# A change to a kernel

A Trainium2 kernel in raw Bass for eight cores. Each change is traced through the code before it is run; then its result is given, and at the end why.

## The inputs

From the reference program:

~~~python
kernel_name = 'mk_vit_tower_d2_tok_img768_r4_a6e4ff'
~~~

The reference program's inputs, by name, type and shape, before any split over the cores:

~~~text
x: float32 [32, 3, 96, 96]
L0_tok_W: float32 [192, 3, 16, 16]
L0_tok_b: float32 [192]
L0_attn_w_qkv: float32 [192, 576]
L0_attn_tab_vk: float32 [30, 16]
L0_attn_tab_hk: float32 [30, 16]
L0_attn_tab_vv: float32 [30, 16]
L0_attn_tab_hv: float32 [30, 16]
L0_attn_w_proj: float32 [192, 192]
L0_attn_b_proj: float32 [192]
L0_ffn_P: float32 [8, 192, 16]
L0_ffn_C: float32 [8, 64, 16]
L0_ffn_W1: float32 [8, 64, 16, 32]
L0_ffn_b1: float32 [8, 64, 32]
L0_ffn_W2: float32 [8, 64, 32, 16]
L0_ffn_b2: float32 [8, 64, 16]
L0_ffn_G1: float32 [128, 64]
L0_ffn_g1b: float32 [64]
L0_ffn_G2: float32 [64, 192]
L0_ffn_g2b: float32 [192]
L1_attn_norm_scale: float32 [192]
L1_attn_norm_bias: float32 [192]
L1_attn_W_attn: float32 [192, 576]
L1_attn_b_attn: float32 [576]
L1_attn_W_proj: float32 [192, 192]
L1_attn_b_proj: float32 [192]
L1_attn_sinks: float32 [12]
L1_attn_rezero: float32 [1]
L1_ffn_w_in: float32 [1024, 192]
L1_ffn_g_in: float32 [192]
L1_ffn_w_out: float32 [192, 512]
L1_ffn_g_out: float32 [512]
~~~

## The kernel

This version passes the check below. Parts that the changes do not touch are left out, as marked.

~~~python
import concourse.bass as bass
from concourse import mybir
from contextlib import ExitStack
F32, BF16 = mybir.dt.float32, mybir.dt.bfloat16
ACT, ALU, AX = mybir.ActivationFunctionType, mybir.AluOpType, mybir.AxisListType
CORES = 8
ALL_IMAGES, SIDE, PATCH = 32, 96, 16
IMAGES = ALL_IMAGES // CORES
GRID = SIDE // PATCH
TOK = GRID * GRID
NT = IMAGES * TOK
PER = 2
GROUPS = IMAGES // PER
GT = PER * TOK
E = 192
EC = E // 2
HEADS, HD = 12, 16
HP = 32
HG = HEADS // 4
QW = 64
NTW = (IMAGES - 1) * TOK + QW
PK = 3 * PATCH * PATCH // 128
ROWS, COLS = 7, 5
S_, R_, M_, H_, TOPK, G_ = 8, 16, 64, 32, 4, 64
# ... lines 25 to 28 left out
W1_COLS = M_ * H_ + S_ * M_ * H_ // (S_ * R_)
EBLK = M_ // 32
# ... lines 31 to 34 left out
W_PARTS, Z_PARTS = (0, 1, 0, 1, 0, 2), (0, 0, 1, 1, 2, 0)
PRODUCTS = len(W_PARTS)
BIAS_ROW = R_ * PRODUCTS
STACK = BIAS_ROW + 3
MAIN, QUAD = 128, 32
LEFT = NT - MAIN
HALVES = 2
HH = S_ // HALVES
VH = HH + 1
W1_CHUNKS = 4
W_CHUNKS, W_CHUNK, W_FROM, W_AT = 4, 512, 6, 10
def spread(ap, axis, n):
    ap = ap.unsqueeze(axis)
    shape = list(ap.shape)
    shape[axis] = n
# ... lines 50 to 52 left out
def images(ap):
    return ap.rearrange("p (b t) -> p b t", t=TOK)
def out_quadrant(j):
    return 2 * (j % 2) + j // 2
def position_classes(ap):
    v = images(ap)
# ... lines 59 to 64 stand in the diff
        self.nc, self.ps, self.banks, self.ident, self.src, self.xnT = nc, ps, banks, ident, src, xnT
        self.scale, self.bias = scale, bias
        self.stats, self.mean_var = sb(f"{tag}_stats", [GT, GROUPS, 6]), sb(f"{tag}_mean_var", [GT, GROUPS, 2])
        self.rstd, self.xn = sb(f"{tag}_rstd", [GT, GROUPS]), sb(f"{tag}_xn", [GT, GROUPS, E])
        self.steps, self.rooted, self.inverted, self.normed = (sem(f"{tag}_{n}") for n in
                                                               ("steps", "rooted", "inverted", "normed"))
        self.turned, self.copied = sem(f"{tag}_turned"), sem(f"{tag}_copied")
    def token_stats(self, dve, ready, p):
        dve.wait_ge(ready, p + 1)
        self.nc.vector.bn_stats(self.stats[:, p, :], self.src[:, p, :]).then_inc(self.steps, 1)
    def token_mean_var(self, dve, p):
        dve.wait_ge(self.steps, 2 * p + 1)
        self.nc.vector.bn_aggr(self.mean_var[:, p, :], self.stats[:, p, :]).then_inc(self.steps, 1)
    def normalise(self, dve, p):
# ... lines 79 to 81 left out
        self.nc.vector.tensor_scalar(self.xn[:, p, :], self.src[:, p, :], self.mean_var[:, p, 0:1],
                                     self.rstd[:, p:p + 1], ALU.subtract, ALU.mult).then_inc(self.normed, 1)
    def vector(self, dve, ready, make):
# ... lines 85 to 88 left out
        dve.wait_ge(self.steps, 2)
# ... lines 90 to 100 left out
    def scalar_roots(self, act):
        for p in range(GROUPS):
            act.wait_ge(self.steps, 2 * p + 2)
# ... lines 104 to 113 left out
    def scalar(self, act, p):
        act.wait_ge(self.turned, p + 1)
        turned = self.turned_rows(p)
        if self.scale is None:
            self.nc.scalar.copy(self.xnT[0:EC, :, group(p)], turned).then_inc(self.copied, 1)
# ... lines 119 to 129 left out
    def await_tokens(self, eng):
        eng.wait_ge(self.copied, GROUPS)
class Attention:
    BANK = (0, 4)
    def __init__(self, nc, tag, sem, sb, ps, ident, QT, KT, va, UT, start, sinks=None):
        self.nc, self.ps, self.ident, self.QT, self.KT, self.va, self.UT = nc, ps, ident, QT, KT, va, UT
# ... lines 136 to 141 left out
        self.steps, self.exp_ready = sem(f"{tag}_softmax_steps"), sem(f"{tag}_exp")
# ... lines 143 to 145 left out
        self.n = 0
    def gpsimd(self, pool):
        for p in range(GROUPS):
# ... lines 149 to 157 stand in the diff
                for j in range(4):
# ... lines 159 to 165 stand in the diff
        for n in range(HEADS // 2):
            pair = self.probs[p][:, n * 128:(n + 1) * 128]
            out = self.ps[:, self.BANK[p] + n // 4, n % 4 * 128:(n % 4 + 1) * 128]
            last = self.nc.tensor.transpose(out, pair, self.ident[:, :])
# ... lines 170 to 192 left out
    def shift(self, dve, p):
        nc, top = self.nc, self.top[:, p, :]
        dve.wait_ge(self.scored, p + 1)
        nc.vector.reduce_max(self.by_head(top), self.scores_of(p), AX.X).then_inc(self.steps, 1)
        self.n += 1
        dve.wait_ge(self.steps, self.n)
        if self.sinks is not None:
            nc.vector.tensor_tensor(top, top, self.sinks[:, :], ALU.max).then_inc(self.steps, 1)
            self.n += 1
            dve.wait_ge(self.steps, self.n)
# ... lines 203 to 233 left out
    def copy_turned(self, eng, copy, p, half):
        eng.wait_ge(self.turned, 2 * p + half + 1)
        first, last = 4 * half, (4, HEADS // 2)[half]
        copy(self.pt[p][:, first:last, :].rearrange("k n q -> k (n q)"),
             self.ps[:, self.BANK[p] + half, 0:(last - first) * 128]).then_inc(self.turned_copied, 1)
    def copy_sums(self, eng, copy, p, half):
        eng.wait_ge(self.summed, p + 1)
        rows = slice(64 * half, 64 * (half + 1))
        copy(self.UT[rows, :, group(p)], self.ps[rows, self.BANK[p] + 2 + half, 0:HG * GT].rearrange(
            "f (g q) -> f g q", g=HG)).then_inc(self.sums_copied, 1)
    def vector(self, dve, values_copied, sums_alone=False):
        copy = self.nc.vector.tensor_copy
# ... lines 246 to 254 left out
    def scalar(self, act, copy_values, meanwhile=None, sums_alone=False):
        copy = self.nc.scalar.copy
# ... lines 257 to 268 left out
    def await_sums(self, eng, p):
        eng.wait_ge(self.sums_copied, 2 * p + 2)
def free_size(shape):
    n = 1
    for k in shape[1:]:
        n *= k
# ... lines 275 to 284 stand in the diff
    "w2": ("W2",),
    "ffn": ("gb_in", "gb_out", "w_in", "w_out"),
    "attention1": ("wq1", "wk1", "wv1", "rope_q", "rope_k", "fold", "mask1", "sinks", "norm_scale", "norm_bias", "wp1",
                   "bp1", "rezero"),
}
X_LOADS = [(0, 1), (1, 2), (2, 4), (4, PK)]
EARLY_PACKS = ("w1", "qkv0", "places0", "keys0", "sums0")
def program(nc, ins, shapes, ins_types, out):
    with ExitStack() as ctx:
        def sem(name):
            return ctx.enter_context(nc.semaphore(name))
        def allocator(stack):
            return lambda name, shape, dt=F32: stack.enter_context(nc.sbuf_tensor(name, shape, dt))
        sb, opening, closing = allocator(ctx), ExitStack(), ExitStack()
        early, late = allocator(opening), allocator(closing)
        ps = ctx.enter_context(nc.psum_tensor("banks", [128, 8, 512], F32))
        held, tiles, loaded = {}, {}, {}
        def hold(pack, sb):
            members = PACKS[pack]
            loaded[pack], tiles[pack] = sem(f"loaded_{pack}"), []
            for dt, tail in ((F32, "f"), (BF16, "b")):
                names = [n for n in members if ins_types[n] == dt]
                if names:
# ... lines 308 to 311 left out
                    for n in names:
                        shape, size = shapes[n], free_size(shapes[n])
# ... lines 314 to 320 left out
        def load(eng, pack):
            for tile, src in tiles[pack]:
                eng.dma_start(tile[:], src).then_inc(loaded[pack], 16)
        def await_pack(eng, pack):
            eng.wait_ge(loaded[pack], 16 * len(tiles[pack]))
        for pack in PACKS:
            if pack not in EARLY_PACKS:
                hold(pack, sb)
        ident = held["ident"]
# ... lines 330 to 337 left out
        sums_cleared, w_measured = sem("w_sums_cleared"), sem("w_measured")
        w_scaled, w_rounded = sem("w_scaled"), sem("w_rounded")
        zeros, zeros_ready = sb("zeros", [128, 512], BF16), sem("zeros_ready")
# ... lines 341 to 349 stand in the diff
        z_parts = [sb(f"z_part{n}", [128, NT], BF16) for n in range(3)]
        z_stack = sb("z_parts_by_row", [STACK, S_, NT], BF16)
        z_ones, z_done, z_ready = sem("z_bias_rows"), sem("z_product"), sem("z_ready")
# ... lines 353 to 357 left out
        best_ready, wanted_ready, e_centred = sem("best_ready"), sem("wanted_ready"), sem("expert_scores_centred")
        marked_ready, e_exp, weighed = sem("scores_marked_ready"), sem("expert_exp_ready"), sem("experts_weighed")
        best_centred, best_exp_ready = sem("best_centred"), sem("best_exp_ready")
        share_steps, e_shared = sem("share_steps"), sem("expert_exp_shared")
        w_cut = [sem(f"weight_parts_cut{h}") for h in range(HALVES)]
# ... lines 363 to 368 left out
        norm1 = LayerNorm(nc, "ln1", sem, sb, ps, (3, 4), ident, held["eps"][0:GT, 0:1], h1, xnT1)
        for pack in EARLY_PACKS:
            if pack != "w1":
                hold(pack, early)
        emb = early("x_and_tok_w", [128, PK, NT + E])
# ... lines 374 to 380 stand in the diff
        q0_done, k0_done, v0_done = sem("q0_product"), sem("k0_product"), sem("v0_product")
        base_ready, k0_ready, v0_ready = sem("q0_scaled"), sem("k0_ready"), sem("v0_ready")
        q0_classed, q0_ready = sem("q0_classed"), sem("q0_ready")
        o0_classed, o0_ready, out0_done = sem("o0_classed"), sem("o0_ready"), sem("out0_product")
        h1_ready, h2_ready, h3_ready = sem("h1_ready"), sem("h2_ready"), sem("h3_ready")
        hold("w1", early)
# ... lines 387 to 393 stand in the diff
        sc, marked = late("expert_scores", [128, HALVES, VH, W]), late("scores_marked", [128, HALVES, VH, W])
        best, wanted = late("best", [128, HALVES, VH, 8]), late("wanted", [128, HALVES, VH, 8])
        ex, best_exp = late("expert_exp", [128, HALVES, VH, M_]), late("best_exp", [128, HALVES, VH, TOPK])
        total = late("exp_total", [128, HALVES, VH])
        w_rest = late("weight_rest", [128, HALVES, VH * M_])
        w_parts = late("weight_parts", [128, HALVES, VH * EBLK, 3, 32], BF16)
# ... lines 400 to 403 left out
        norm2 = LayerNorm(nc, "ln2", sem, late, ps, (3, 4), ident, held["eps"][0:GT, 0:1], h2, xnT2[:, :, 0:NT], held["norm_scale"],
                          held["norm_bias"])
        attn1 = Attention(nc, "a1", sem, late, ps, ident, QT1, KT1, va1, UT1,
# ... lines 407 to 429 left out
        up_done, silu_ready, y_ready, y_squared = (sem("f_up_product"), sem("f_silu"), sem("f_y_ready"),
                                                   sem("f_y_squared"))
        y_steps, y_quantised, y_turned, y_copied = (sem("f_y_steps"), sem("f_y_quantised"), sem("f_y_turned"),
                                                    sem("f_y_copied"))
        down_done, res_ready, stored = sem("f_down_product"), sem("result_ready"), sem("result_stored")
        def head_columns(bank, rows=128):
            return ps[0:rows, bank, 0:HG * NT]
        def unit(u):
            half, rest = divmod(u, HU)
            row, rest = divmod(rest, EBLK * HH)
            blk, j = divmod(rest, HH)
            return half, j, row + 8 * blk, row
# ... lines 442 to 451 left out
        def turned_parts(bank):
            return ps[0:96, bank, :].bitcast(BF16)[:, 0:VH * MAIN].rearrange("m (j t) -> m j t", t=MAIN)
# ... lines 454 to 458 left out
        def stay_warm(n, bank):
            for _ in range(n):
                nc.tensor.matmul(ps[:, bank, :], zeros[:, 0:128], zeros[:, :], start=True, stop=True)
# ... lines 462 to 473 left out
        def cut_weights(eng, ops, h):
            parts, left = w_parts[:, h, :, :, :], by_block(w_rest[:, h, :])
            eng.wait_ge(weighed, h + 1)
            ops.tensor_copy(parts[:, :, 0, :], weights_flat(h)).then_inc(w_cut[h], 1)
            eng.wait_ge(w_cut[h], 1)
            ops.tensor_tensor(left, weights_flat(h), parts[:, :, 0, :], ALU.subtract).then_inc(w_cut[h], 1)
            eng.wait_ge(w_cut[h], 2)
            ops.tensor_copy(parts[:, :, 1, :], left).then_inc(w_cut[h], 1)
            eng.wait_ge(w_cut[h], 3)
            ops.tensor_tensor(parts[:, :, 2, :], left, parts[:, :, 1, :], ALU.subtract).then_inc(w_cut[h], 1)
        def preload(function, column):
            nc.scalar.activation(act_junk[0:1, column:column + 1], zeros[0:1, 0:1], function)
# ... lines 486 to 518 stand in the diff
                for p in range(GROUPS):
# ... lines 520 to 526 stand in the diff
                stay_warm(5, 7)
                both = 2
                for k, p in ([(k, p) for k in range(both) for p in range(GROUPS)]
                             + [(k, p) for p in range(GROUPS) for k in range(both, PK)]):
                    for n, (lo, hi) in enumerate(X_LOADS):
                        if lo == k and p == 0:
                            pe.wait_ge(emb_loaded[n], 16)
                    last = nc.tensor.matmul(ps[0:GT, p, 0:E], emb[:, k, group(p)], emb[:, k, NT:NT + E],
# ... lines 535 to 544 stand in the diff
                for bank, w, done in ((4, "wq0", q0_done), (5, "wk0", k0_done)):
                    for g in range(HG):
                        for a in range(2):
                            last = nc.tensor.matmul(ps[0:held[w].shape[3], bank, g * NT:(g + 1) * NT], held[w][:, a, g, :],
                                                    xnT0[:, a, 0:NT], start=a == 0, stop=a == 1)
                    last.then_inc(done, 1)
                def values(xnT, w, done):
                    for b in range(IMAGES):
                        for odd in range(2):
                            for a in range(2):
                                last = nc.tensor.matmul(
                                    ps[QW * odd:QW * (odd + 1), VBANK, VCOL + b * EC:VCOL + (b + 1) * EC], xnT[:, a, b * TOK:b * TOK + QW],
                                    w[:, a, odd * EC:(odd + 1) * EC], start=a == 0, stop=a == 1)
                    last.then_inc(done, 1)
                def by_classes(matrices, src, bank, done):
                    out = head_columns(bank, matrices.shape[2])
                    for n, (cols, to) in enumerate(zip(position_classes(src), position_classes(out))):
                        last = nc.tensor.matmul(to, matrices[:, n, :], cols, start=n == 0, stop=n == CLASSES - 1,
# ... lines 563 to 576 stand in the diff
                    attn0.turn(pe, p)
                    stay_warm(2, attn0.sums_bank(p))
                    pe.wait_ge(v0_ready, 1)
                    attn0.weighted_sums(pe, p)
                    stay_warm((4, 2)[p], (0, 5)[p])
                await_pack(pe, "sums0")
                for p in range(GROUPS):
                    attn0.await_sums(pe, p)
# ... lines 585 to 594 left out
                await_pack(pe, "choice")
# ... lines 596 to 607 left out
                for h in range(HALVES):
                    nc.tensor.matmul(ps[:, SBANK[h], 0:HALF], zT[:, 0:MAIN], held["C"][:, h * HALF:(h + 1) * HALF],
                                     start=True, stop=True)
                    for j in range(HH):
                        last = nc.tensor.matmul(ps[QUAD * j:QUAD * (j + 1), SBANK[h], HALF:HALF + M_], zT[:, MAIN:MAIN + QUAD],
                                                held["C"][:, (HH * h + j) * M_:(HH * h + j + 1) * M_], start=True, stop=True)
# ... lines 614 to 634 stand in the diff
                    for odd in range(2):
                        for q in range(S_ // 2):
                            rows = slice(QUAD * q, QUAD * (q + 1))
                            last = nc.tensor.matmul(ps[0:BIAS_ROW, q, odd * NT:(odd + 1) * NT],
# ... lines 639 to 646 stand in the diff
                    if t >= 3:
                        pe.wait_ge(gelu_done, t - 2)
                    for u in triple(t):
# ... lines 650 to 681 left out
                def second(c4):
                    first_unit = 4 * c4
                    half = first_unit // HU
                    to = ps[:, 7, half * NT:(half + 1) * NT]
# ... lines 686 to 691 left out
                    for u in range(first_unit, first_unit + 4):
                        _, j, _, _ = unit(u)
                        last = nc.tensor.matmul(to[HP * j:HP * j + R_, :], held["W2"][:, u * R_:(u + 1) * R_],
                                                hidden[:, at_unit(u):at_unit(u) + NT], start=False,
                                                stop=u % HU >= HU - 4, skip_group_check=True)
                    last.then_inc(y_done, 1)
# ... lines 698 to 704 stand in the diff
                await_pack(pe, "experts")
                await_pack(pe, "w2")
                for i in range(SEXTETS):
# ... lines 708 to 732 left out
                await_pack(pe, "attention1")
# ... lines 734 to 742 left out
                nc.tensor.matmul(head_columns(4), held["fold"][:, :], k1_roped[:, :], start=True, stop=True).then_inc(
# ... lines 744 to 772 left out
                for p in range(GROUPS):
                    pe.wait_ge(x_copied, p + 1)
                    for n in (1, 0):
                        for a in range(2):
# ... lines 777 to 783 stand in the diff
                        last = nc.tensor.transpose(bank_bf16(128, 2 + p, 4 * GT)[:, a * GT:(a + 1) * GT],
                                                   yq[:, p, a * 128:(a + 1) * 128], held["identb"][0:GT, 0:GT])
                    last.then_inc(y_turned, 1)
                    pe.wait_ge(y_copied, p + 1)
                    for a in range(4):
                        last = nc.tensor.matmul(ps[0:GT, p, 0:E], yqT[p][:, a * GT:(a + 1) * GT], w_q[1][:, a, :],
                                                start=a == 0, stop=a == 3)
# ... lines 791 to 796 stand in the diff
                norm0.scalar_roots(act)
# ... lines 798 to 806 stand in the diff
                    nc.scalar.copy(va[:, :, :, 0:HD], ps[:, VBANK, VCOL:VCOL + IMAGES * EC].rearrange(
                        "k (b h d) -> k b h d", b=IMAGES, d=HD)).then_inc(ready, 1)
                def values0():
# ... lines 810 to 813 left out
                nc.scalar.copy(OT0[0:32, :, :].rearrange("f g t -> f (g t)"), head_columns(0)[0:32, :]).then_inc(o0_ready, 1)
                preload(ACT.Sqrt, 7)
                norm1.scalar_roots(act)
                for p in range(GROUPS):
# ... lines 818 to 828 stand in the diff
                    act.wait_ge(e_centred, h + 1)
                    nc.scalar.activation(ex[:, h, :, :], ex[:, h, :, :], ACT.Exp).then_inc(e_exp, 1)
                    if h == 0:
                        act.wait_ge(z_stacked, 1)
                        nc.scalar.copy(z_stack[0:BIAS_ROW, :, :].rearrange("k (q s) t -> k q (s t)", s=2),
                                       ps[0:BIAS_ROW, 0:S_ // 2, 0:2 * NT]).then_inc(z_copied, 1)
                preload(ACT.Gelu_apprx_tanh, 1)
                for t in range(TRIPLES):
# ... lines 837 to 842 left out
                    if t == W_FROM:
                        await_pack(act, "ffn")
                        act.wait_ge(sums_cleared, 2)
                    if t >= W_FROM and (t - W_FROM) % 2 == 0 and (t - W_FROM) // 2 < len(WEIGHT_CHUNKS):
                        k, c = WEIGHT_CHUNKS[(t - W_FROM) // 2]
                        flat = held[("w_in", "w_out")[k]].rearrange("p a n -> p (a n)")
                        cols = slice(c * W_CHUNK, min((c + 1) * W_CHUNK, flat.shape[1]))
                        nc.scalar.activation(w_q[k][:, :, :].rearrange("p a n -> p (a n)")[:, cols], flat[:, cols], ACT.Abs,
                                             accum_out=w_sums[0:flat.shape[0], k, c:c + 1]).then_inc(w_measured, 1)
# ... lines 852 to 855 left out
                await_pack(act, "attention1")
# ... lines 857 to 860 left out
                nc.scalar.copy(KT1[:, :], head_columns(4)).then_inc(k1_ready, 1)
# ... lines 862 to 869 left out
                def copy_x(p):
                    act.wait_ge(x_turned, p + 1)
                    nc.scalar.copy(xqT[p][:, :], bank_bf16(EC, 2 + p, 2 * GT)).then_inc(x_copied, 1)
# ... lines 873 to 877 left out
                def squares(p):
                    act.wait_ge(y_ready, p + 1)
# ... lines 880 to 890 left out
                                     scale=1.0 / FF).then_inc(y_rooted, 1)
                for p in range(GROUPS):
                    act.wait_ge(y_turned, p + 1)
# ... lines 894 to 899 stand in the diff
                def embedded(p):
                    dve.wait_ge(tok_done, p + 1)
# ... lines 902 to 913 stand in the diff
                    o0_ready, 1)
                dve.wait_ge(hb0_ready, 1)
                def attended(p):
                    dve.wait_ge(out0_done, p + 1)
                    nc.vector.tensor_tensor(h1[:, p, :], ps[0:GT, 1 + p, 0:E], hb0[:, p, :], ALU.add).then_inc(h1_ready, 1)
                norm1.vector(dve, h1_ready, attended)
                nc.vector.memset(sc[:, :, :, M_:W], SENTINEL).then_inc(sentinels, 1)
# ... lines 921 to 930 left out
                def find_best(h):
                    dve.wait_ge(e_copied, h + 1)
# ... lines 933 to 938 stand in the diff
                    nc.vector.tensor_copy(wanted[:, h, :, 0:TOPK], best[:, h, :, 0:TOPK]).then_inc(wanted_ready, 1)
                def mark(h):
                    dve.wait_ge(wanted_ready, h + 1)
                    for s in range(VH):
                        last = nc.vector.match_replace(marked[:, h, s, :], wanted[:, h, s, :], sc[:, h, s, :], 2 * TAKEN)
                    last.then_inc(marked_ready, 1)
                def shares(h):
                    dve.wait_ge(best_exp_ready, h + 1)
                    nc.vector.reduce_sum(total[:, h, :], best_exp[:, h, :, :], AX.X).then_inc(share_steps, 1)
                    dve.wait_ge(share_steps, 2 * h + 1)
                    nc.vector.reciprocal(total[:, h, :], total[:, h, :]).then_inc(share_steps, 1)
                def weigh(h):
                    dve.wait_ge(e_shared, h + 1)
                    dve.wait_ge(marked_ready, h + 1)
                    nc.vector.scalar_tensor_tensor(ex[:, h, :, :], marked[:, h, :, 0:M_], TAKEN, ex[:, h, :, :],
                                                   ALU.is_lt, ALU.mult).then_inc(weighed, 1)
                def copy_weights(h):
                    dve.wait_ge(g_turned, h + 1)
                    bank = pair_of_half(h)
                    to = g_stack[:, EBLK * HH * h:EBLK * HH * (h + 1), :]
                    for blk in range(EBLK):
                        parts, own = turned_parts(bank + blk), to[:, HH * blk:HH * (blk + 1), :]
                        nc.vector.tensor_copy(own[:, :, 0:MAIN], parts[:, 0:HH, :])
                        last = nc.vector.tensor_copy(own[:, :, MAIN:NT], parts[:, HH, :].rearrange(
                            "m (j t) -> m j t", t=QUAD)[:, :, 0:LEFT])
                    last.then_inc(g_copied, 1)
                    for q in range(HH // 2):
# ... lines 966 to 980 stand in the diff
                    units = sextet(i)
                    wide = (len(units) // 3 if len(units) > 3 else 1, min(len(units), 3) * NT)
# ... lines 983 to 992 left out
                    if i == W_AT + 2:
                        dve.wait_ge(w_scaled, 3)
                        nc.vector.reciprocal(w_inv[:, :], w_step[:, :]).then_inc(w_scaled, 1)
                        nc.vector.tensor_scalar(w_unit[:, :], w_step[:, :], 1.0 / 127.0, None, ALU.mult).then_inc(w_scaled, 1)
                    own = hidden[:, at_unit(6 * i):at_unit(6 * i) + len(units) * NT].rearrange("p (b n) -> p b n", b=wide[0])
                    nc.vector.tensor_tensor(own, own, ps[:, pair_of_sextet(i):pair_of_sextet(i) + wide[0], 0:wide[1]],
                                            ALU.mult).then_inc(mult_done, 1)
# ... lines 1000 to 1003 left out
                def expert_layer_added(p):
                    dve.wait_ge(g2_done, p + 1)
                    nc.vector.tensor_tensor(h2[:, p, :], ps[0:GT, 1 + p, 0:E], hb1[:, p, :], ALU.add).then_inc(
# ... lines 1007 to 1010 left out
                await_pack(dve, "attention1")
                dve.wait_ge(k1_done, 1)
                nc.vector.tensor_tensor(images(k1_roped[:, :]), images(head_columns(5)),
                                        spread(held["rope_k"][:, :], 1, HG * IMAGES), ALU.mult).then_inc(k1_parts, 1)
                dve.wait_ge(q1_done, 1)
                nc.vector.tensor_tensor(images(QT1[:, :]), images(head_columns(6)),
                                        spread(held["rope_q"][:, :], 1, HG * IMAGES), ALU.mult).then_inc(q1_ready, 1)
# ... lines 1018 to 1093 left out
            def _(pool):
# ... lines 1095 to 1098 left out
                def add_bias(dst, src, ready, bias, done):
                    pool.wait_ge(ready, GROUPS)
                    nc.gpsimd.tensor_tensor(dst[:, :, :], src[:, :, :], spread(bias, 1, GROUPS), ALU.add).then_inc(
                        done, 1)
                nc.gpsimd.memset(zT[:, NT:MAIN + QUAD], 0.0).then_inc(z_padded, 1)
                await_pack(pool, "w1")
                W1 = held["W1"]
# ... lines 1106 to 1109 left out
                await_pack(pool, "places0")
                nc.gpsimd.tensor_copy(va0[:, :, :, :].rearrange("k b h d -> k (b h) d"),
                                      spread(held["v_start0"], 1, IMAGES * HEADS // 2)).then_inc(va0_started, 1)
# ... lines 1113 to 1124 left out
                await_pack(pool, "sums0")
                add_bias(hb0, h0, h0_ready, held["bp0"][:, :], hb0_ready)
                def centre(h):
                    pool.wait_ge(e_copied, h + 1)
                    pool.wait_ge(best_ready, h + 1)
                    nc.gpsimd.tensor_tensor(ex[:, h, :, :], sc[:, h, :, 0:M_], spread(best[:, h, :, 0], 2, M_),
                                            ALU.subtract).then_inc(e_centred, 1)
                def share_out(h):
                    pool.wait_ge(e_exp, h + 1)
                    pool.wait_ge(share_steps, 2 * h + 2)
# ... lines 1135 to 1142 stand in the diff
                add_bias(hb1, h1, h1_ready, held["g2b"][:, :], hb1_ready)
                nc.gpsimd.memset(xnT2[:, :, :], 1.0).then_inc(pads1, 1)
                nc.gpsimd.memset(va1[:, :, :, :], 0.0).then_inc(pads1, 1)
                attn1.gpsimd(pool)
                await_pack(pool, "attention1")
                nc.gpsimd.tensor_scalar(scaled_bias[:, :], held["bp1"][:, :], held["rezero"][0:GT, :], None,
                                        ALU.mult).then_inc(scaled_bias_ready, 1)
                pool.wait_ge(w_scaled, 4)
                for k, w in enumerate((held["w_in"], held["w_out"])):
                    nc.gpsimd.tensor_scalar(w, w, w_inv[0:w.shape[0], k:k + 1], ROUND, ALU.mult, ALU.add).then_inc(
# ... lines 1153 to 1159 left out
                pool.wait_ge(y_ready, 1)
                nc.gpsimd.tensor_tensor(yg[:, 0, :], y[:, 0, :], held["gb_out"][0:GT, :], ALU.mult).then_inc(y0_gained, 1)
def laid_out(x, x_own, np, bf16):
# ... lines 1163 to 1174 left out
    def rows(w):
# ... lines 1176 to 1191 left out
    R0, C0, MAXREL = HD, HD + ROWS + 1, 14
# ... lines 1193 to 1197 left out
    def classes(tab_v, tab_h, value_side):
        m = z(CLASSES, 4, HP, 4, HP)
        def fill(n, tab, count, base, k):
            idx = [0 if k == count or j == count else min(max(j - k, -MAXREL), MAXREL) + MAXREL + 1
                   for j in range(count + 1)]
            for h in range(4):
                if value_side:
                    m[n, h, base:base + count + 1, h, :HD] = tab[idx]
                else:
                    m[n, h, :HD, h, base:base + count + 1] = tab[idx].T
        for k in range(ROWS):
            fill(k, tab_v, ROWS, R0, k)
        for k in range(COLS):
            fill(ROWS + k, tab_h, COLS, C0, k)
        fill(CLASSES - 1, tab_v, ROWS, R0, ROWS)
        fill(CLASSES - 1, tab_h, COLS, C0, COLS)
        for n in (*range(ROWS), CLASSES - 1):
            for h in range(4):
# ... lines 1216 to 1222 stand in the diff
        v0[:, t, R0 + (ROWS if t == 0 else (t - 1) // COLS)] = 1
        v0[:, t, C0 + (COLS if t == 0 else (t - 1) % COLS)] = 1
    out["v_start0"] = v0.reshape(128, HP)
    out["ident"] = np.eye(128, dtype=f)
    out["identb"] = np.eye(128, dtype=f).astype(bf16)
    out["P"] = rows(a["L0_ffn_P"].transpose(1, 0, 2).reshape(E, S_ * R_))
    C = z(S_, R_, S_, M_)
    b2 = z(2, M_, S_ // 2, 4, HP)
    for s in range(S_):
        C[s, :, s, :] = a["L0_ffn_C"][s].T
# ... lines 1233 to 1239 stand in the diff
    zsel = z(4, 2, R_, 2, 3, R_, PRODUCTS)
    for k, n in enumerate(Z_PARTS):
        for odd in range(2):
            zsel[:, odd, range(R_), odd, n, range(R_), k] = 1
# ... lines 1244 to 1291 left out
    for pack, names in PACKS.items():
# ... lines 1293 to 1325 left out
~~~

## The check

Each version is built for the chip and then run in the instruction-level simulator with its race detector on. The run must end, and the outputs must be finite and agree with the reference within bounds. A version can fail by a data race, a semaphore race, a deadlock, NaN or inf, wrong values, a read of memory that it has not written, or a refusal by the build. The simulator fills memory that was never written with NaN and refuses most reads of bytes that still belong to an earlier tile.

## Change 1, to the kernel above

~~~diff
--- before.py
+++ after.py
@@ -59,6 +59,7 @@
     grid = v[:, :, 1:TOK].rearrange("p b (r c) -> p b r c", c=COLS)
     return ([grid[:, :, r, :] for r in range(ROWS)] + [grid[:, :, :, c] for c in range(COLS)] + [v[:, :, 0:1]])
 CLASSES = ROWS + COLS + 1
+KEY_SLOTS = ROWS + 1
 class LayerNorm:
     def __init__(self, nc, tag, sem, sb, ps, banks, ident, eps, src, xnT, scale=None, bias=None):
         self.eps = eps
@@ -149,9 +150,10 @@
             self.nc.gpsimd.memset(self.probs[p][:, :].rearrange("q (h x) -> q h x", x=QW)[:, :, TOK:QW],
                                   0.0).then_inc(self.cleared, 1)
     def scores(self, pe, p):
-        for j in range(4):
-            self.nc.tensor.matmul(self.ps[:, self.BANK[p] + j, 0:HG * TOK], self.start[0], self.start[1], start=True,
-                                  stop=False, skip_group_check=True)
+        if self.start is not None:
+            for j in range(4):
+                self.nc.tensor.matmul(self.ps[:, self.BANK[p] + j, 0:HG * TOK], self.start[0], self.start[1], start=True,
+                                      stop=False, skip_group_check=True)
         for g in range(HG):
             for bb in range(PER):
                 at = g * NT + (p * PER + bb) * TOK
@@ -159,7 +161,7 @@
                     last = self.nc.tensor.matmul(
                         self.ps[QW * bb:QW * bb + TOK, self.BANK[p] + j, g * TOK:(g + 1) * TOK],
                         self.QT[HP * j:HP * (j + 1), at:at + TOK], self.KT[HP * j:HP * (j + 1), at:at + TOK],
-                        start=False, stop=True, skip_group_check=True)
+                        start=self.start is None, stop=True, skip_group_check=True)
         last.then_inc(self.scored, 1)
     def turn(self, pe, p):
         pe.wait_ge(self.probs_ready, p + 1)
@@ -275,10 +277,10 @@
     return n
 PACKS = {
     "first": ("tok_b", "ident", "eps"),
-    "w1": ("W1",),
     "qkv0": ("wq0", "wk0", "wv0"),
     "places0": ("kconst", "v_start0"),
     "keys0": ("key_classes",),
+    "w1": ("W1",),
     "sums0": ("value_classes", "wp0", "bp0"),
     "choice": ("P", "C", "identb", "zsel"),
     "experts": ("sel", "b2", "G1", "g1b", "G2", "g2b"),
@@ -341,9 +343,6 @@
         act_junk = sb("act_junk", [1, 9])
         w_stack = sb("w1_parts_by_row", [STACK, S_, M_ * H_], BF16)
         w1_cut, w1_stacked = sem("w1_cut"), sem("w1_parts_stacked")
-        w1_parts_out = [sem(f"w1_part{n}_out") for n in range(3)]
-        scratch_w1 = nc.dram_tensor("scratch_w1", (3, S_ * R_, M_ * H_), BF16, kind="Internal").ap()
-        scratch_b1 = nc.dram_tensor("scratch_b1", (3, 128, W1_COLS - M_ * H_), BF16, kind="Internal").ap()
         xnT1 = sb("xnT1", [EC, 2, NT])
         zT, z_rest = sb("zT", [128, MAIN + QUAD]), sb("z_rest", [128, NT])
         z_padded = sem("z_padded")
@@ -374,7 +373,7 @@
         emb_loaded = [sem(f"loaded_embedding{k}") for k in range(len(X_LOADS))]
         tok_done, h0_ready = sem("tok_done"), sem("h0_ready")
         xnT0 = early("xnT0", [EC, 2, NTW])
-        base, QT0, KT0 = early("q0_scaled", [HEADS // HG * HD, HG * NT]), early("QT0", [128, HG * NT]), early("KT0", [128, HG * NT])
+        base, QT0, KT0 = early("q0_scaled", [128, HG * NT]), early("QT0", [128, HG * NT]), early("KT0", [128, HG * NT])
         va0, va0_started = early("va0", [128, IMAGES, HEADS // 2, HP]), sem("va0_started")
         UT0, OT0 = early("UT0", [128, HG, NT]), early("OT0", [HEADS // HG * HD, HG, NT])
         pads0, pads1 = sem("pads0_cleared"), sem("pads1_cleared")
@@ -387,7 +386,7 @@
         w1_parts = [early(f"w1_part{n}", [128, W1_COLS], BF16) for n in range(3)]
         norm0 = LayerNorm(nc, "ln0", sem, early, ps, (2, 3), ident, held["eps"][0:GT, 0:1], h0, xnT0[:, :, 0:NT])
         attn0 = Attention(nc, "a0", sem, early, ps, ident, QT0, KT0, va0, UT0,
-                          (zeros[:, 0:128], zeros[:, 0:HG * TOK]))
+                          None)
         opening.close()
         ctx.enter_context(closing)
         W = M_ + TOPK
@@ -486,33 +485,28 @@
         VBANK, VCOL = Attention.BANK[1] + 3, 512 - IMAGES * EC
         def bank_bf16(rows, bank, width):
             return ps[0:rows, bank, :].bitcast(BF16)[:, 0:width]
+        def load_x(eng, k):
+            lo, hi = X_LOADS[k]
+            eng.dma_start(emb[:, lo:hi, :], ins["emb"][:, lo:hi, :]).then_inc(emb_loaded[k], 16)
         with nc.Block() as block:
             @block.sync
             def _(sp):
-                for k, (lo, hi) in enumerate(X_LOADS):
-                    sp.dma_start(emb[:, lo:hi, :], ins["emb"][:, lo:hi, :]).then_inc(emb_loaded[k], 16)
-                for pack in PACKS:
-                    if pack not in ("experts", "w2", "ffn", "attention1"):
-                        load(sp, pack)
-                def part_out(n):
+                load_x(sp, 0)
+                load_x(sp, 2)
+                load(sp, "first")
+                for pack in ("places0", "keys0", "w1", "sums0", "choice"):
+                    load(sp, pack)
+                def part_stacked(n):
                     sp.wait_ge(w1_cut, (1, 3, 4)[n])
-                    sp.dma_start(scratch_w1[n], w1_parts[n][:, 0:M_ * H_]).then_inc(w1_parts_out[n], 16)
-                    sp.dma_start(scratch_b1[n], w1_parts[n][:, M_ * H_:W1_COLS]).then_inc(w1_parts_out[n], 16)
-                def part_stacked(n):
-                    sp.wait_ge(w1_parts_out[n], 2 * 16)
                     for k, part in enumerate(W_PARTS):
                         if part == n:
                             sp.dma_start(w_stack[k:BIAS_ROW:PRODUCTS, :, :],
-                                         scratch_w1[n].rearrange("(s r) n -> r s n", r=R_)).then_inc(w1_stacked, 16)
-                part_out(0)
+                                         w1_parts[n][:, 0:M_ * H_]).then_inc(w1_stacked, 16)
+                    sp.dma_start(w_stack[BIAS_ROW + n:BIAS_ROW + n + 1, :, :],
+                                 w1_parts[n][:, M_ * H_:W1_COLS]).then_inc(w1_stacked, 16)
+                for n in range(3):
+                    part_stacked(n)
                 load(sp, "experts")
-                part_stacked(0)
-                part_out(1)
-                part_stacked(1)
-                part_out(2)
-                part_stacked(2)
-                sp.dma_start(w_stack[BIAS_ROW:STACK, :, :].rearrange("n s c -> n (s c)"),
-                             scratch_b1.rearrange("n p c -> n (p c)")).then_inc(w1_stacked, 16)
                 load(sp, "w2")
                 load(sp, "ffn")
                 load(sp, "attention1")
@@ -520,7 +514,7 @@
                     sp.wait_ge(res_ready, p + 1)
                     sp.dma_start(out[group(p), :], res[:, p, :]).then_inc(stored, 16)
                 sp.wait_ge(stored, GROUPS * 16)
-                sp.wait_ge(w1_stacked, 16 * (PRODUCTS + 1))
+                sp.wait_ge(w1_stacked, 16 * (PRODUCTS + 3))
             @block.tensor
             def _(pe):
                 pe.wait_ge(zeros_ready, 1)
@@ -535,10 +529,17 @@
                                             start=k == 0, stop=k == PK - 1)
                     if k == PK - 1:
                         last.then_inc(tok_done, 1)
+                    elif p == GROUPS - 1 and k < both or p == 0 and k == 3:
+                        stay_warm(3, 7)
+                stay_warm(4, 7)
+                pe.wait_ge(h0_ready, 1)
+                stay_warm(4, 7)
+                pe.wait_ge(norm0.steps, 4)
+                stay_warm(4, 7)
                 await_pack(pe, "first")
-                stay_warm(6, 7)
                 for p in range(GROUPS):
                     norm0.tensor(pe, p)
+                stay_warm(2, 7)
                 await_pack(pe, "qkv0")
                 pe.wait_ge(pads0, 1)
                 norm0.await_tokens(pe)
@@ -563,14 +564,23 @@
                                                 skip_group_check=True)
                     last.then_inc(done, 1)
                 await_pack(pe, "keys0")
-                pe.wait_ge(base_ready, 1)
-                by_classes(held["key_classes"], base[:, :], 6, q0_classed)
-                stay_warm(3, 7)
+                pe.wait_ge(base_ready, 2)
+                cols, to = position_classes(base[:, :]), [position_classes(head_columns(bank)) for bank in (6, 7)]
+                sides = ([*range(ROWS), CLASSES - 1], [*range(ROWS, CLASSES)])
+                for i in range(KEY_SLOTS):
+                    for side, rows in enumerate((slice(0, 64), slice(64, 128))):
+                        if i < len(sides[side]):
+                            n = sides[side][i]
+                            last = nc.tensor.matmul(to[side][n], held["key_classes"][rows, i, :], cols[n][rows],
+                                                    start=i == 0, stop=i == len(sides[side]) - 1, skip_group_check=True)
+                last.then_inc(q0_classed, 1)
+                stay_warm(3, 2)
                 pe.wait_ge(k0_ready, 1)
+                pe.wait_ge(q0_ready, 1)
+                attn0.scores(pe, 0)
                 pe.wait_ge(q0_ready, 2)
-                attn0.scores(pe, 0)
+                attn0.scores(pe, 1)
                 values(xnT0, held["wv0"], v0_done)
-                attn0.scores(pe, 1)
                 pe.wait_ge(attn0.shifted, 1)
                 stay_warm(2, attn0.BANK[0] + 3)
                 for p in range(GROUPS):
@@ -614,21 +624,21 @@
                     last.then_inc(e_scored, 1)
                 def turn_weights(h):
                     bank = pair_of_half(h)
-                    pe.wait_ge(w_cut[h], 4)
-                    for blk in range(EBLK):
-                        def parts(s):
-                            return w_parts[:, h, EBLK * s + blk, :, :].rearrange("t k m -> t (k m)")
-                        to = turned_parts(bank + blk)
-                        for j in range(VH):
-                            nc.tensor.transpose(to[:, j, :], parts(j), held["identb"][:, :])
+                    pe.wait_ge(weighed, h + 1)
                     for q in range(HH // 2):
                         to = turned_weights(bank + q)
                         nc.tensor.transpose(to[:, 0:MAIN], ex[:, h, 2 * q:2 * q + 2, :].rearrange("t s m -> t (s m)"),
                                             ident[:, :])
                         for odd in range(2):
                             j = 2 * q + odd
-                            last = nc.tensor.matmul(to[M_ * odd:M_ * (odd + 1), MAIN:NT], ex[:, h, HH, :],
-                                                    ident[:, QUAD * j:QUAD * j + LEFT], start=True, stop=True)
+                            nc.tensor.matmul(to[M_ * odd:M_ * (odd + 1), MAIN:NT], ex[:, h, HH, :],
+                                             ident[:, QUAD * j:QUAD * j + LEFT], start=True, stop=True)
+                    pe.wait_ge(w_cut[h], 4)
+                    for blk in range(EBLK):
+                        to = turned_parts(bank + blk)
+                        for j in range(VH):
+                            parts = w_parts[:, h, EBLK * j + blk, :, :].rearrange("t k m -> t (k m)")
+                            last = nc.tensor.transpose(to[:, j, :], parts, held["identb"][:, :])
                     last.then_inc(g_turned, 1)
                 for n in range(3):
                     pe.wait_ge(z_cut, (1, 3, 4)[n])
@@ -639,8 +649,10 @@
                                                     held["zsel"][rows, odd, n, :], z_parts[n][rows, :],
                                                     start=n == 0 and odd == 0, stop=n == 2, skip_group_check=True)
                 last.then_inc(z_stacked, 1)
-                stay_warm(9, 4)
-                pe.wait_ge(w1_stacked, 16 * (PRODUCTS + 1))
+                stay_warm(4, 4)
+                pe.wait_ge(best_ready, 1)
+                stay_warm(4, 4)
+                pe.wait_ge(w1_stacked, 16 * (PRODUCTS + 3))
                 pe.wait_ge(z_ones, 1)
                 pe.wait_ge(z_copied, 1)
                 def first(t):
@@ -698,7 +710,10 @@
                 ahead, chunks = 5, 0
                 for t in range(3):
                     first(t)
-                stay_warm(10, 6)
+                pe.wait_ge(share_steps, 2)
+                stay_warm(5, 6)
+                pe.wait_ge(weighed, 1)
+                stay_warm(4, 6)
                 turn_weights(0)
                 for t in range(3, ahead):
                     first(t)
@@ -777,7 +792,11 @@
                             last = nc.tensor.matmul(ps[0:GT, 4 + 2 * p + n, :], xqT[p][:, a * GT:(a + 1) * GT],
                                                     w_q[0][:, a, n * FF:(n + 1) * FF], start=a == 0, stop=a == 1)
                         last.then_inc(up_done, 1)
-                stay_warm(20, 3)
+                stay_warm(12, 3)
+                pe.wait_ge(y_ready, 1)
+                stay_warm(8, 3)
+                pe.wait_ge(y_steps, 2)
+                stay_warm(4, 3)
                 for p in range(GROUPS):
                     pe.wait_ge(y_quantised, p + 1)
                     for a in range(4):
@@ -791,6 +810,9 @@
                     last.then_inc(down_done, 1)
             @block.scalar
             def _(act):
+                load_x(act, 1)
+                load_x(act, 3)
+                load(act, "qkv0")
                 act.wait_ge(zeros_ready, 1)
                 preload(ACT.Sqrt, 0)
                 await_pack(act, "first")
@@ -798,9 +820,7 @@
                 for p in range(GROUPS):
                     norm0.scalar(act, p)
                 act.wait_ge(q0_done, 1)
-                nc.scalar.mul(base[:, :], head_columns(4, HEADS // HG * HD), HD ** -0.5).then_inc(base_ready, 1)
-                act.wait_ge(q0_classed, 1)
-                nc.scalar.copy(QT0[0:64, :], ps[0:64, 6, 0:HG * NT]).then_inc(q0_ready, 1)
+                nc.scalar.mul(base[0:64, :], head_columns(4, HEADS // HG * HD), HD ** -0.5).then_inc(base_ready, 1)
                 def copy_values(attn, va, done, ready):
                     act.wait_ge(done, 1)
                     act.wait_ge(attn.scored, 2)
@@ -818,11 +838,11 @@
                     norm1.scalar(act, p)
                 act.wait_ge(z_done, 1)
                 nc.scalar.copy(zT[:, 0:NT], ps[:, 5, 0:NT]).then_inc(z_ready, 1)
-                preload(ACT.Exp, 8)
                 for h in range(HALVES):
                     act.wait_ge(e_scored, h + 1)
                     nc.scalar.copy(sc[:, h, :, 0:M_], ps[:, SBANK[h], 0:VH * M_].rearrange(
                         "t (s m) -> t s m", s=VH)).then_inc(e_copied, 1)
+                preload(ACT.Exp, 8)
                 for h in range(HALVES):
                     act.wait_ge(best_centred, h + 1)
                     nc.scalar.activation(best_exp[:, h, :, :], best_exp[:, h, :, :], ACT.Exp).then_inc(best_exp_ready, 1)
@@ -894,6 +914,7 @@
                     nc.scalar.copy(yqT[p][:, :], bank_bf16(128, 2 + p, 4 * GT)).then_inc(y_copied, 1)
             @block.vector
             def _(dve):
+                nc.vector.memset(ps[:, :, 0:HG * TOK], 0.0)
                 nc.vector.memset(zeros[:, :], 0.0).then_inc(zeros_ready, 1)
                 nc.vector.memset(z_stack[BIAS_ROW:STACK, :, :], 1.0).then_inc(z_ones, 1)
                 await_pack(dve, "first")
@@ -902,12 +923,19 @@
                     nc.vector.tensor_tensor(h0[:, p, :], ps[0:GT, p, 0:E], held["tok_b"][:, :], ALU.add).then_inc(
                         h0_ready, 1)
                 norm0.vector_one_by_one(dve, h0_ready, embedded)
+                dve.wait_ge(q0_done, 1)
+                nc.vector.tensor_scalar(base[64:128, :], head_columns(4, HEADS // HG * HD), HD ** -0.5, None,
+                                        ALU.mult).then_inc(base_ready, 1)
                 await_pack(dve, "places0")
                 dve.wait_ge(k0_done, 1)
                 nc.vector.tensor_tensor(images(KT0[:, :]), images(head_columns(5)),
                                         spread(held["kconst"][:, :], 1, HG * IMAGES), ALU.add).then_inc(k0_ready, 1)
                 dve.wait_ge(q0_classed, 1)
-                nc.vector.tensor_copy(QT0[64:128, :], ps[64:128, 6, 0:HG * NT]).then_inc(q0_ready, 1)
+                for p in range(GROUPS):
+                    def of_group(ap):
+                        return ap.rearrange("f (g b t) -> f g b t", g=HG, t=TOK)[:, :, PER * p:PER * (p + 1), :]
+                    nc.vector.tensor_tensor(of_group(QT0[:, :]), of_group(head_columns(6)), of_group(head_columns(7)),
+                                            ALU.add).then_inc(q0_ready, 1)
                 attn0.vector(dve, v0_ready)
                 dve.wait_ge(o0_classed, 1)
                 nc.vector.tensor_copy(OT0[32:64, :, :].rearrange("f g t -> f (g t)"), head_columns(0)[32:64, :]).then_inc(
@@ -933,6 +961,7 @@
                     for s in range(VH):
                         last = nc.vector.max(best[:, h, s, :], sc[:, h, s, 0:M_])
                     last.then_inc(best_ready, 1)
+                def centre_best(h):
                     dve.wait_ge(best_ready, h + 1)
                     nc.vector.tensor_tensor(best_exp[:, h, :, :], best[:, h, :, 0:TOPK],
                                             spread(best[:, h, :, 0], 2, TOPK), ALU.subtract).then_inc(best_centred, 1)
@@ -966,15 +995,17 @@
                         last = nc.vector.tensor_copy(wt[:, 2 * h + q, :], turned_weights(bank + q))
                     last.then_inc(wt_copied, 1)
                 find_best(0)
+                centre_best(0)
                 mark(0)
+                find_best(1)
                 shares(0)
-                find_best(1)
+                centre_best(1)
                 weigh(0)
                 cut_weights(dve, nc.vector, 0)
                 mark(1)
+                copy_weights(0)
                 shares(1)
                 weigh(1)
-                copy_weights(0)
                 for i in range(SEXTETS):
                     if i == ROUTE1:
                         copy_weights(1)
@@ -1135,8 +1166,8 @@
                     nc.gpsimd.tensor_tensor(ex[:, h, :, :], ex[:, h, :, :], spread(total[:, h, :], 2, M_),
                                             ALU.mult).then_inc(e_shared, 1)
                 centre(0)
+                centre(1)
                 share_out(0)
-                centre(1)
                 share_out(1)
                 cut_weights(pool, nc.gpsimd, 1)
                 await_pack(pool, "experts")
@@ -1216,7 +1247,12 @@
                 m[n, h, range(HD), h, range(HD)] = 1
         m = m[:, :, :, :, :HD] if value_side else m[:, :, :HD]
         return m.reshape(CLASSES, m.shape[1] * m.shape[2], -1).transpose(1, 0, 2)
-    out["key_classes"] = classes(a["L0_attn_tab_vk"], a["L0_attn_tab_hk"], False)
+    keys, halves = classes(a["L0_attn_tab_vk"], a["L0_attn_tab_hk"], False), z(2, 64, KEY_SLOTS, 4, HP)
+    halves[0, :, 0:ROWS] = keys[:, 0:ROWS].reshape(64, ROWS, 4, HP)
+    halves[1, :, 0:COLS] = keys[:, ROWS:ROWS + COLS].reshape(64, COLS, 4, HP)
+    halves[0, :, ROWS, :, :C0] = keys[:, CLASSES - 1].reshape(64, 4, HP)[:, :, :C0]
+    halves[1, :, COLS, :, C0:] = keys[:, CLASSES - 1].reshape(64, 4, HP)[:, :, C0:]
+    out["key_classes"] = halves.reshape(128, KEY_SLOTS, 128)
     out["value_classes"] = classes(a["L0_attn_tab_vv"], a["L0_attn_tab_hv"], True)
     v0 = z(2, QW, HP)
     for t in range(TOK):
@@ -1233,7 +1269,7 @@
         b2[s % 2, :, s // 2, s % 4, :R_] = a["L0_ffn_b2"][s]
     out["C"] = C.reshape(128, S_ * M_)
     out["b2"] = b2.reshape(128, S_ // 2, 128)
-    out["W1"] = np.concatenate([a["L0_ffn_W1"].transpose(0, 2, 1, 3).reshape(S_ * R_, M_ * H_),
+    out["W1"] = np.concatenate([a["L0_ffn_W1"].transpose(2, 0, 1, 3).reshape(R_ * S_, M_ * H_),
                                 a["L0_ffn_b1"].reshape(S_ * R_, -1)], axis=1)
     w2 = a["L0_ffn_W2"].reshape(HALVES, HH, EBLK, CH // EBLK, 128, R_)
     out["W2"] = w2.transpose(4, 0, 3, 2, 1, 5).reshape(128, -1)
~~~

### Trace

1. Hunks in order.
 - `KEY_SLOTS = 8`; `scores` skips the zero matmuls if `start is None` and uses `start=True`.
 - `w1` is issued later; the DRAM scratches and `w1_parts_out` go.
 - `base` grows from 64 to 128 partitions; attn0 gets `None`.
 - SP: split x loads, and direct SBUF-to-SBUF `part_stacked`; the `w1_stacked` total becomes 16*9.
 - PE: more `stay_warm` and waits; key classes go to banks 6 and 7; `values` moves after both scores; `turn_weights` is reordered.
 - ACT: DMAs, a half `base`, no QT0 copy, a later Exp preload.
 - DVE: PSUM memset, the other half of `base`, a QT0 add by group, split `centre_best`, reordered routing.
 - Pool: `centre(1)` earlier.
 - Host: `key_classes` [128, 8, 128], W1 rows as (r s).

2. Scores without a zero start. TOK = 36, HG = 3, so a bank holds 108 columns on rows 0..35 and 64..99. Each (g, bb, j) writes its own block once. By the Trainium skill's PSUM page, `first_mm` clears bits and not data, so a later `start=True` in the bank loses nothing. Are rows 36..63 and 100..127 unwritten? `nc.vector.memset(ps[:, :, 0:HG * TOK], 0.0)` fills all eight banks, and later writers leave finite values. The memset has no increment, but the following `zeros` memset on the same in-order engine carries `zeros_ready`, which PE awaits before its first matmul. Closed.

3. W1 staging. The source is [128, 2048] with partition r*8+s; the destination is rows k, k+6, ..., 16 of them, [16, 8, 2048]. Flat order agrees: 262144 elements each side. The bias source [128, 128] and destination [1, 8, 2048] both hold 16384. The shapes differ though the counts match; no printed line shows such a DMA being refused. Increments: 6 products + 3 bias = 9, matching `16 * (PRODUCTS + 3)` on PE and SP.

4. Does a late tile overwrite `w1_parts` while the DMAs still read it? Late tiles written early (`sc` 2880 B, `marked` 2880 B, up to `w_parts`) end near 15.6 KB. Early tiles before W1 come to more than 35 KB, so `w1_parts` lies higher. Pool's `xnT2` and `va1` memsets follow `cut_weights(pool, ..., 1)`, which awaits `weighed` 2; DVE's `weigh(1)` now follows `copy_weights(0)`, which awaits `g_turned`, and PE gives that after its `w1_stacked` wait. Ordered.

5. Key classes. Side 0 has classes 0..6 and 12, eight matmuls into bank 6; side 1 has 7..12, six into bank 7. Each side covers every column once, so i = 0 clears and the rest overwrite. Row tiles 0 and 64 use different banks. The host puts class 12 below column C0 = 24 in slot 7 of half 0, and from 24 in slot 5 of half 1. The sum equals the old product. `of_group` p = 0 and 1 fill the columns scores(0) and scores(1) read, under `q0_ready` 1 and 2.

6. Routing for deadlock. DVE: find_best(0), centre_best(0), mark(0), find_best(1), shares(0), centre_best(1), weigh(0). Pool's centre(1) needs `best_ready` 2, given before shares(0). ACT's h = 0 exponentials need `best_centred` 1 and `e_centred` 1; shares(0) then yields `share_steps` 2, and share_out(0) yields `e_shared` 1. PE's `share_steps` and `weighed` waits follow. copy_weights(0) needs `g_turned` 1, which depends on none of the h = 1 work that follows it on DVE. `wanted` is still copied inside `centre_best`, ahead of each mark. No cycle.

7. `turn_weights` now writes fp32 turns before the bf16 parts. Nothing there accumulates; both wait for their inputs, and the single increment is on the last transpose. Closed as far as the columns of `turned_weights`, which are left out.

8. `values` writes bank 7 (VBANK = 4+3, columns 128..511) after scores(1) has raised `scored` to 2. Could DVE's `shift(1)` read bank 7 meanwhile? `attn0.vector(dve, v0_ready)` receives `values_copied`, whose use is left out. ACT's copy of bank 7 also starts at `scored` 2, so a wait on `v0_ready` before shift(1) is a likely use; it would order the new writes too. This stays undecided.

9. The two halves of `base`. ACT: `act.wait_ge(q0_done, 1)`, then `nc.scalar.mul(base[0:64, :], head_columns(4, HEADS // HG * HD), ...)`. DVE: `dve.wait_ge(q0_done, 1)`, then `tensor_scalar(base[64:128, :], head_columns(4, HEADS // HG * HD), ...)`. HEADS // HG * HD = 12 // 3 * 16 = 64, so both read `ps[0:64, 4, 0:432]`: same bank, same quadrants 0 and 1. The outputs are disjoint SBUF rows, so there is no byte race there.

10. Does anything separate the two reads? ACT reaches its wait after `norm0.scalar` for both p, DVE after its norm0 work; both finished before PE could form q0, since PE waited in `norm0.await_tokens`. Both engines are therefore normally parked on `q0_done` and released by the same increment. `base_ready` is only raised by them and awaited by PE at 2; neither waits for the other. The Trainium skill's PSUM page says ScalarE and VectorE reads of one bank and quadrant at once raise a collision, reads against reads included. The old QT0 copies split partitions 0:64 and 64:128, and the OT0 copies split 0:32 and 32:64; the new pair shares quadrants.

11. Other new accesses: ACT-issued loads use their own semaphores and `loaded_qkv0`; `key_classes` falls from 6656 to 4096 B per partition, so space shrinks. PE's waits on `norm0.steps` 4 and `h0_ready` 1 are met by DVE's two groups.

12. Weighing: arithmetic, counts and waits close. The fault met first is the unordered ACT and DVE access to bank 4 on partitions 0..63, simultaneous on practically every schedule. The possible bank 7 overlap of step 8 would be the same kind. The forecast is a PSUM bank conflict, with doubt over whether the detector counts two reads.

Verdict before the run: it fails with a data race (chance of passing: 33 in 100).

### Result

The version was refused by the build.

~~~text
AssertionError: tensor_tensor: in0 and in1 cannot both be in PSUM; an instruction reads at most one non-scalar input from PSUM (copy one to SBUF first)
  line 1359, in kernel: program(nc, args, shapes, types, out)
  line 915, in program: @block.vector
  line 937, in _: nc.vector.tensor_tensor(of_group(QT0[:, :]), of_group(head_columns(6)), of_group(head_columns(7)),
~~~

## Trying a fix

The build refuses the DVE add at line 937; lines 915 and 1359 only lead to it. `ps` is the PSUM tensor, and `head_columns` slices it, so `of_group(head_columns(6))` and `of_group(head_columns(7))` are both PSUM tensor inputs of one `tensor_tensor`. Change 1 split the key classes over banks 6 and 7 and added this sum in place of two copies. A repair must bring one product to SBUF first. QT0 can hold bank 6's product, and then add bank 7 in place, with a semaphore between copy and add. Keeping both on DVE adds no second reader of these banks. No other printed instruction takes two PSUM tensors. The bank 4 overlap of steps 9 and 10 is ordered too: DVE waits for ACT's `base_ready`.

~~~diff
--- before.py
+++ after.py
@@ -381,4 +381,5 @@
         base_ready, k0_ready, v0_ready = sem("q0_scaled"), sem("k0_ready"), sem("v0_ready")
         q0_classed, q0_ready = sem("q0_classed"), sem("q0_ready")
+        q0_copied = sem("q0_copied")
         o0_classed, o0_ready, out0_done = sem("o0_classed"), sem("o0_ready"), sem("out0_product")
         h1_ready, h2_ready, h3_ready = sem("h1_ready"), sem("h2_ready"), sem("h3_ready")
@@ -925,4 +926,5 @@
                 norm0.vector_one_by_one(dve, h0_ready, embedded)
                 dve.wait_ge(q0_done, 1)
+                dve.wait_ge(base_ready, 1)
                 nc.vector.tensor_scalar(base[64:128, :], head_columns(4, HEADS // HG * HD), HD ** -0.5, None,
                                         ALU.mult).then_inc(base_ready, 1)
@@ -932,8 +934,10 @@
                                         spread(held["kconst"][:, :], 1, HG * IMAGES), ALU.add).then_inc(k0_ready, 1)
                 dve.wait_ge(q0_classed, 1)
+                nc.vector.tensor_copy(QT0[:, :], head_columns(6)).then_inc(q0_copied, 1)
+                dve.wait_ge(q0_copied, 1)
                 for p in range(GROUPS):
                     def of_group(ap):
                         return ap.rearrange("f (g b t) -> f g b t", g=HG, t=TOK)[:, :, PER * p:PER * (p + 1), :]
-                    nc.vector.tensor_tensor(of_group(QT0[:, :]), of_group(head_columns(6)), of_group(head_columns(7)),
+                    nc.vector.tensor_tensor(of_group(QT0[:, :]), of_group(QT0[:, :]), of_group(head_columns(7)),
                                             ALU.add).then_inc(q0_ready, 1)
                 attn0.vector(dve, v0_ready)
~~~

Each add now has one PSUM input, and `q0_copied` orders it after the copy. PE still sees `q0_ready` 1 and 2 for the two groups. One semaphore is added where the change removed three, and no tile grows. ACT raises `base_ready` without needing the waiting DVE, so no cycle arises. The refusal may have hidden later faults: the bank 7 overlap of step 8, or the reordered routing against left-out lines. A pass is likelier than not. Chance of passing: 73 in 100.

The patched version passed the check.

The pass confirms that the add builds and that counts and values agree; the patched version was not run on a chip. The patch cures the fault and keeps the split over banks 6 and 7. It gives up one overlap: ACT and DVE now scale the halves of `base` in turn. One copy of bank 6 serves both groups and precedes the first add. The copy to SBUF is one repair and not, as the try says, the only one: accumulating all classes in bank 6, as before the change, also keeps to the limit. No run tested the `base_ready` wait alone, so its need is not proven by the check.

## Why change 1 failed

The rule is in the message and in the Trainium skill's PSUM page: a VectorE instruction takes at most one tensor input from PSUM. Different banks do not help, because the limit counts inputs, and it is checked when the DVE block is built, before any semaphore or schedule matters. The kernel before the change kept within it: all classes accumulated in bank 6, and two single-input copies filled QT0.

The trace in hindsight. Step 5 missed the fault. What it checked holds: it went through the arithmetic, in its words "The sum equals the old product", and then the semaphores around `of_group`, but never asked where the two inputs of the add live. The diff line, the printed `head_columns` and the PSUM page were enough to forecast that the add breaks the limit.

Steps 9 and 10 named a second fault, the ACT and DVE reads of bank 4 on the same 64 rows. The failing version was never simulated, so no run shows whether the detector counts two reads. By the PSUM page the hazard is sound. The patched version orders the two reads: DVE awaits `base_ready` 1, which ACT's multiply raises. Step 12 ranked this fault first although a refusal by the build precedes every schedule, and so its verdict of a data race was wrong.

Step 8 left a bank 7 overlap undecided. The patched version passes with that order unchanged, so the check reports nothing there. Whether a wait keeps `shift(1)` apart from the writes of `values` rests on lines of `Attention.vector` that are left out.

Step 4 misadds: `sc` and `marked` are 2 × 5 × 68 × 4 = 2720 B each, not 2880, so the late tiles through `w_parts` end at 15240 B before any padding. Its conclusion stands.

To carry over. For an elementwise VectorE instruction with two tensor inputs, such as an add of two halves of a PSUM sum, trace each input back to its tensor: at most one may be in PSUM, whichever banks they use. Pointer scalars do not count.
